# A change to a kernel

A Trainium2 kernel in Tile for eight cores. Each change is traced through the code before it is run; then its result is given, and at the end why.

## The inputs

From the reference program:

~~~python
kernel_name = 'mk_macaron_d2_jaxref_r4_27bbb6'
~~~

The reference program's inputs, by name, type and shape, before any split over the cores:

~~~text
L0_attn_x: bfloat16 [4, 1024, 256]
L0_attn_W: bfloat16 [32, 256]
L0_attn_b: bfloat16 [32]
L0_ffn_w_gate: bfloat16 [704, 256]
L0_ffn_w_up: bfloat16 [704, 256]
L0_ffn_w_down: bfloat16 [256, 704]
L1_attn_w_attn: bfloat16 [768, 256]
L1_attn_b_attn: bfloat16 [768]
L1_attn_w_proj: bfloat16 [256, 256]
L1_attn_b_proj: bfloat16 [256]
L1_ffn_gate_w: bfloat16 [256, 8]
L1_ffn_gate_b: bfloat16 [8]
L1_ffn_sw1: bfloat16 [1, 256, 512]
L1_ffn_sb1: bfloat16 [1, 512]
L1_ffn_sw2: bfloat16 [1, 256, 256]
L1_ffn_sb2: bfloat16 [1, 256]
L1_ffn_rw1: bfloat16 [8, 256, 512]
L1_ffn_rb1: bfloat16 [8, 512]
L1_ffn_rw2: bfloat16 [8, 256, 256]
L1_ffn_rb2: bfloat16 [8, 256]
~~~

## The kernel

This version passes the check below. Parts that the changes do not touch are left out, as marked.

~~~python
from contextlib import ExitStack
import numpy as np
import concourse.bass as bass
from concourse import mybir
from concourse.libnrt import (
    TRN2_NUM_CORES_PER_NODE,
    PhysicalAddress,
    get_dma_mask_from_physical,
    logical_to_physical_core_id,
)
BF = mybir.dt.bfloat16
F16 = mybir.dt.float16
F32 = mybir.dt.float32
I32 = mybir.dt.int32
AF = mybir.ActivationFunctionType
ALU = mybir.AluOpType
AX = mybir.AxisListType
NODE = TRN2_NUM_CORES_PER_NODE
GROUP = [list(range(8))]
BN = 44
WSC = 256.0
XSC = 16.0
HSC = 4.0
def input_shard_spec():
    return {
        "L0_attn_x": (("core_a", "core_b"), None, None),
        "L0_ffn_w_down": (("core_a", "core_b", "hbm"), None),
    }
def _arms():
    same = all(
        logical_to_physical_core_id(i, 0, trn_type="TRN2")
        == logical_to_physical_core_id(i, 1, trn_type="TRN2")
        for i in range(NODE)
    )
    return NODE if same else 4 * NODE
def _route(arm, rank):
    base = arm.logical - arm.logical % 8
    dst = logical_to_physical_core_id(base + rank, arm.node_id_4, trn_type="TRN2")
    pa = PhysicalAddress.from_phys(dst)
    mask = get_dma_mask_from_physical(int(arm) % NODE, dst)
    return pa, mask
def kernel(tc, ins, outs):
    nc = tc.nc
    with ExitStack() as st:
        _Kernel(tc, nc, ins, outs[0], st).run()
class _Kernel:
    def __init__(self, tc, nc, ins, out, st):
        self.rot = 0
        self.tc, self.nc, self.ins, self.out = tc, nc, ins, out
        self.keep = st.enter_context(tc.tile_pool(name="keep", bufs=1))
        self.st = st
        self.dram = st.enter_context(tc.tile_pool(name="dr", bufs=1, space=bass.MemoryType.DRAM))
    def weave(self, tasks):
        done, live = set(), [list(t) for t in tasks]
        while live:
            for t in list(live):
                if not set(t[2]) <= done:
                    continue
# ... lines 59 to 63 left out
                except StopIteration:
                    live.remove(t)
                    done.add(t[0])
    def big(self, name="big"):
        return self.psum.tile([128, 2, 512], F32, name=name, tag="big", bufs=2)
    def cv(self, name="cv"):
        return self.psum.tile([128, 2, 512], F32, name=name, tag="cv", bufs=1)
    def any3(self, name):
        self.rot = (self.rot + 1) % 3
        return self.cv(name) if self.rot == 2 else self.big(name)
    def sm(self, shape=(128, 512), dt=F32, name="sm"):
        return self.psum.tile(list(shape), dt, name=name, tag="sm", bufs=self.nsm)
    def w(self, shape, dt, tag, bufs=2):
        return self.work.tile(list(shape), dt, name=tag, tag=tag, bufs=bufs)
    def k(self, shape, dt, name):
        return self.keep.tile(list(shape), dt, name=name)
    def phase(self, name):
        s = ExitStack()
        self.nsm = 4 if name == "a" else 2
        self.psum = s.enter_context(self.tc.tile_pool(
            name="ps" + name, bufs=2, space=bass.MemoryType.PSUM, reuse_waits="tile"))
        self.kp = s.enter_context(self.tc.tile_pool(name="kp" + name, bufs=1, reuse_waits="tile"))
        self.work = s.enter_context(self.tc.tile_pool(name="wk" + name, bufs=2, reuse_waits="tile"))
        return s
    def kk(self, shape, dt, name):
        return self.kp.tile(list(shape), dt, name=name)
    def load(self):
        nc, ins = self.nc, self.ins
        warm = self.k([1, 8], F32, "warm")
        nc.vector.memset(warm[:], 0.0)
        nc.scalar.activation(warm[:], warm[:], AF.Silu)
        pid = nc.sync.partition_id()
        par = pid % 2
        x = ins["L0_attn_x"]
        self.xin = self.kk([128, 4, 256], BF, "xin")
        wg = ins["L0_ffn_w_gate"][:, :].rearrange("(b j) k -> j b k", j=16)
        wu = ins["L0_ffn_w_up"][:, :].rearrange("(b j) k -> j b k", j=16)
        self.wgu_raw = self.kk([88, 2, 256], BF, "wgu_raw")
        for m, src in enumerate((wg, wu)):
            for i in range(2):
                nc.sync.dma_start(
                    out=self.wgu_raw[i * 44:(i + 1) * 44, m, :],
                    in_=src[bass.ds(pid * 2 + i, 1), :, :].rearrange("o b k -> (o b) k"),
                )
        self.wd_raw = self.kk([128, 176], BF, "wd_raw")
        for a in range(4):
            nc.scalar.dma_start(
                out=self.wd_raw[a * 32:(a + 1) * 32, :],
                in_=ins["L0_ffn_w_down"][:, a * 176:(a + 1) * 176],
            )
        nc.sync.dma_start(
            out=self.xin[:, 0:2, :], in_=x[0, bass.ds(par * 256, 256), :].rearrange("(t p) c -> p t c", p=128)
        )
        nc.sync.dma_start(
            out=self.xin[:, 2:4, :], in_=x[0, bass.ds(768 - par * 256, 256), :].rearrange("(t p) c -> p t c", p=128)
        )
        ident = np.eye(128, dtype=np.float32)
        kk = np.arange(128)[:, None]
        qq = np.arange(128)[None, :]
        mask = ((kk <= qq) & ~((qq % 2 == 1) & (kk == qq - 1))).astype(np.float32)
        flags = np.zeros((2, 128, 4), np.float32)
        for p in range(2):
            flags[p, :, 0] = p
            flags[p, :, 1] = 1 - p
        sel = np.zeros((128, 1024), np.float32)
        for e in range(8):
            sel[e, e * 128:(e + 1) * 128] = 1
        bones = np.zeros((128, 4), np.float32)
        for h in range(4):
            bones[h * 32:h * 32 + 16, h] = 1
        tab = nc.inline_tensor(np.concatenate([ident, mask, bones], 1), name="tab_const")
        ftab = nc.inline_tensor(flags, name="flag_const")
        stab = nc.inline_tensor(sel[:8], name="sel_const")
        tabs = self.kk([128, 260], F32, "tabs")
        nc.scalar.dma_start(out=tabs[:], in_=tab[:, :])
        self.flags = self.k([128, 4], F32, "flags")
        nc.sync.dma_start(
            out=self.flags[:], in_=ftab[bass.ds(par, 1), :, :].rearrange("o p c -> (o p) c")
        )
        self.par, self.npar = self.flags[:, 0:1], self.flags[:, 1:2]
        self.idf = tabs[:, 0:128]
        self.id16 = self.k([128, 128], F16, "id16")
        self.idb = self.k([128, 128], BF, "idb")
        self.mask = self.k([128, 128], BF, "mask")
        self.bones = self.k([128, 4], F16, "bones")
        nc.vector.tensor_copy(self.id16[:], tabs[:, 0:128])
        nc.gpsimd.tensor_copy(self.idb[:], tabs[:, 0:128])
        nc.gpsimd.tensor_copy(self.mask[:], tabs[:, 128:256])
        nc.gpsimd.tensor_copy(self.bones[:], tabs[:, 256:260])
        self.ones = self.k([1, 512], BF, "ones")
        nc.vector.memset(self.ones[:], 1.0)
        self.zrow = self.k([1, 128], BF, "zrow")
        nc.vector.memset(self.zrow[:], 0.0)
        self.nhalf = self.k([128, 8], F32, "nhalf")
        nc.vector.memset(self.nhalf[:], -0.5)
        self.sel = self.k([8, 8, 128], F16, "sel")
        nc.gpsimd.dma_start(out=self.sel[:].rearrange("p a b -> p (a b)"), in_=stab[:, :])
        self.cw_raw = self.kk([32, 256], BF, "cw_raw")
        nc.scalar.dma_start(out=self.cw_raw[:], in_=ins["L0_attn_W"][:, :])
        self.cb = self.k([1, 32], BF, "cb")
        nc.scalar.dma_start(out=self.cb[:], in_=ins["L0_attn_b"][:].unsqueeze(0))
        self.gw = self.k([128, 2, 8], BF, "gw")
# ... lines 166 to 176 left out
        ba = ins["L1_attn_b_attn"]
        nc.sync.dma_start(
            out=self.bpad[:, :, :, 0:16],
            in_=ba[0:512].rearrange("(o g h d) -> o g h d", o=1, g=8, h=4),
        )
        self.bv = self.k([128, 2], BF, "bv")
        nc.sync.dma_start(out=self.bv[:], in_=ba[512:768].rearrange("(c p) -> p c", p=128))
        self.bp = self.k([1, 256], BF, "bp")
        nc.sync.dma_start(out=self.bp[:], in_=ins["L1_attn_b_proj"][:].unsqueeze(0))
        zero = self.kk([128, 324], F16, "zero")
        nc.vector.memset(zero[:], 0.0)
        self.band = []
        for t in range(2):
            b = self.dram.tile([2, 20736], F16, name=f"band{t}")
            nc.scalar.dma_start(out=b[:].rearrange("a (p n) -> (a p) n", n=324), in_=zero[:])
            self.band.append(b)
        self.res = self.k([128, 4, 256], F32, "res")
    def load_late(self):
        nc, ins = self.nc, self.ins
        gate = self.wdn[0:1, 0, 0:1]
        self.w1 = self.k([128, 9, 2, 512], BF, "w1")
# ... lines 198 to 210 left out
        nc.sync.dma_start(out=self.wp_raw[:], in_=ins["L1_attn_w_proj"][:, :].rearrange("(n p) c -> p n c", p=128))
    def ln_stats(self, srcs):
        nc = self.nc
        n = len(srcs)
        mv = self.w([128, n, 2], F32, f"lnmv{n}", 3)
        for i, s in enumerate(srcs):
            st = self.w([128, 6], F32, "lnst", 4)
            nc.vector.bn_stats(st[:], s)
            nc.vector.bn_aggr(mv[:, i], st[:])
        ve = self.w([128, n], F32, f"lnve{n}", 3)
        rs = self.w([128, n], F32, f"lnrs{n}", 3)
        nb = self.w([128, n], F32, f"lnnb{n}", 3)
        nc.gpsimd.tensor_scalar(ve[:], mv[:, :, 1], 1e-5, None, ALU.add)
        nc.gpsimd.tensor_tensor(rs[:], ve[:], self.nhalf[:, 0:n], ALU.pow)
        nc.vector.scalar_tensor_tensor(nb[:], mv[:, :, 0], -1.0, rs[:], ALU.mult, ALU.mult)
        return [(rs[:, i:i + 1], nb[:, i:i + 1]) for i in range(n)]
    def apply(self, dst, src, sb):
        self.nc.scalar.activation(dst, src, AF.Identity, scale=sb[0], bias=sb[1])
    def exp01(self, dst, src, shape):
        nc = self.nc
        t = self.w(shape, F32, f"ex_t{shape[1]}")
        d = self.w(shape, F32, f"ex_d{shape[1]}")
        nc.scalar.activation(t[:], src, AF.Tanh, scale=0.5)
        nc.vector.tensor_scalar(d[:], t[:], -1.0, 1.0, ALU.mult, ALU.add)
        nc.vector.reciprocal(d[:], d[:])
        nc.vector.scalar_tensor_tensor(dst, t[:], 1.0, d[:], ALU.add, ALU.mult)
    def quant(self, src, p, nb, out, tag, floor=1e-12, sc=1.0, nudge=False, veng=None, oeng=None, nt=1):
        nc = self.nc
        veng, oeng = veng or nc.vector, oeng or nc.vector
        def bc(a):
            return a.unsqueeze(1).to_broadcast([p, 16, nb])
# ... lines 242 to 252 left out
        def qt(dt, tg, bufs=2):
            if n <= 256:
                t = self.w([128, 256], dt, tg + "s", bufs)[:, 0:n]
            else:
                t = self.w([128, 704], dt, tg, bufs)[:, 0:n]
            return t.rearrange("p (a b) -> p a b", b=nb)
# ... lines 259 to 271 left out
        def split(a):
            return a if nt == 1 else a.rearrange("p j (t b) -> p j t b", t=nt)
# ... lines 274 to 283 left out
        pt = self.sm((128, 2, 2, 128), F16, "wt")
# ... lines 285 to 298 left out
    def ffn_weights_down(self):
# ... lines 300 to 313 left out
        pt = self.sm((128, 6, 32), F16, "wt")
# ... lines 315 to 321 left out
        with tc.collective(replica_groups=GROUP, shared_outs=[self.wdn[:]], sems=1) as cc:
# ... lines 323 to 326 left out
            cc.wait_inc(cc.sems[0], 16, acquire=[self.wdn[:]])
    def ffn_in(self, src, res):
        nc = self.nc
        (sb,) = self.ln_stats([src])
# ... lines 331 to 335 left out
        pt = self.sm((128, 2, 128), F16, "fxt")
# ... lines 337 to 342 left out
        res.append(xt)
    def ffn_out(self, res, src, dst):
        nc = self.nc
        xt = res[0]
# ... lines 347 to 369 left out
        pt = self.sm((128, 6, 128), F16, "fht")
# ... lines 371 to 385 left out
        nc.vector.scalar_tensor_tensor(dst, po[:], 0.5 / (WSC * HSC), src, ALU.mult, ALU.add)
    def ffn(self, src, dst):
        res = []
        yield from self.ffn_in(src, res)
        yield
        yield from self.ffn_out(res, src, dst)
    def conv_setup(self):
        nc = self.nc
        pt = self.sm((128, 2, 32), BF, "cwt")
        for kc in range(2):
            nc.tensor.transpose(pt[:, kc, :], self.cw_raw[:, kc * 128:(kc + 1) * 128], self.idb[0:32, 0:32])
        self.cwT = self.k([128, 2, 32], BF, "cwT")
        nc.vector.tensor_copy(self.cwT[:], pt[:])
        self.cxn = self.kk([128, 4, 256], F16, "cxn")
        self.halo = self.kk([32, 2, 256], F16, "halo")
    def conv_ln(self, t):
        (sb,) = self.ln_stats([self.res[:, t, :]])
        self.apply(self.cxn[:, t, :], self.res[:, t, :], sb)
        yield
# ... lines 405 to 423 left out
    def conv(self, half):
        nc = self.nc
        xn = self.cxn
        ts = (2 * half, 2 * half + 1)
        pt = self.sm((128, 2, 2, 128), F16, "cxt")
# ... lines 429 to 431 left out
        xT = self.w([128, 2, 2, 128], F16, "cxT")
        nc.scalar.copy(xT[:], pt[:])
        yield
        pl = self.sm((128, 2, 32), F32, "cpl")[:]
# ... lines 436 to 439 left out
        mx = self.w([128, 2], F32, "cmx")
        nc.vector.tensor_reduce(mx[:], pl, op=ALU.max, axis=AX.X)
        lg = self.w([128, 2, 32], F32, "clg")
# ... lines 443 to 446 left out
        sm = self.w([128, 2], F32, "csm")
        nc.vector.tensor_reduce(sm[:], ex[:], op=ALU.add, axis=AX.X)
        rc = self.w([128, 2], F32, "crc")
        nc.vector.reciprocal(rc[:], sm[:])
        wt = self.w([128, 2, 32], F16, "cw")
        nc.vector.tensor_tensor(wt[:], ex[:], rc[:].unsqueeze(2).to_broadcast([128, 2, 32]), ALU.mult)
        b = self.band[half]
        nc.sync.dma_start(out=b[:, 0:128 * 161].rearrange("t (l c) -> l t c", c=161)[:, :, 0:32], in_=wt[:])
        yield
        bd = self.w([128, 2, 160], F16, "cband")
        nc.sync.dma_start(out=bd[:], in_=b[:, 0:128 * 160].rearrange("t (l c) -> l t c", c=160))
        yield
        yield
        pt = self.sm((128, 2, 2, 128), F16, "cbt")
        bT = self.w([128, 2, 2, 128], F16, "cbT")
        for i in range(2):
            nc.tensor.transpose(pt[:, i, 0, :], bd[:, i, 0:128], self.id16[:])
            nc.tensor.transpose(pt[0:32, i, 1, :], bd[:, i, 128:160], self.id16[:])
        nc.scalar.copy(bT[:, :, 0, :], pt[:, :, 0, :])
        nc.vector.tensor_copy(bT[0:32, :, 1, :], pt[0:32, :, 1, :])
        yield
        for i, t in enumerate(ts):
            po = self.sm((128, 256), F32, "cpo")
            nxt = self.halo[:, half, :] if i else xn[0:32, t + 1, :]
            nc.tensor.matmul(po[:], bT[:, i, 0, :], xn[:, t, :], start=True, stop=False)
            nc.tensor.matmul(po[:], bT[0:32, i, 1, :], nxt, start=False, stop=True)
            nc.vector.tensor_tensor(self.res[:, t, :], po[:], self.res[:, t, :], ALU.add)
    def moe_setup(self):
        nc = self.nc
        pt = self.sm((128, 36), BF, "b1t")
        nc.tensor.transpose(pt[:], self.b1_raw[:], self.idb[0:36, 0:36])
        self.b1 = self.k([128, 36], F32, "b1")
        nc.vector.tensor_copy(self.b1[:], pt[:])
    def route(self, ts, xT, cwT):
        nc = self.nc
        n = len(ts)
        sb = self.ln_stats([self.res[:, t, :] for t in ts])
        c1 = self.cv("mt")
        pl = c1[:, 1, 0:n * 8].rearrange("p (t e) -> p t e", t=n)
        for i, t in enumerate(ts):
            xf = self.w([128, 256], F32, "mxf")
            self.apply(xf[:], self.res[:, t, :], sb[i])
            xh = self.w([128, 2, 256], F16, "mxh")
            nc.vector.tensor_copy(xh[:, 0, :], xf[:])
            nc.vector.tensor_tensor(xh[:, 1, :], xf[:], xh[:, 0, :], ALU.subtract)
            pt = self.big("mtt")[:].bitcast(F16)[:, 0, 0:512].rearrange("p (i c t) -> p i c t", i=2, c=2)
            for k in range(2):
                for kc in range(2):
                    nc.tensor.transpose(pt[:, k, kc, :], xh[:, k, kc * 128:(kc + 1) * 128], self.id16[:])
            xl = self.w([128, 2, 128], F16, "mxl")
            nc.scalar.copy(xT[:, :, i * 128:(i + 1) * 128], pt[:, 0])
            nc.vector.tensor_copy(xl[:], pt[:, 1])
            for kc in range(2):
                nc.tensor.matmul(pl[:, i], xT[:, kc, i * 128:(i + 1) * 128], self.gw[:, kc, :], start=kc == 0, stop=False)
                nc.tensor.matmul(pl[:, i], xl[:, kc, :], self.gw[:, kc, :], start=False, stop=False)
            nc.tensor.matmul(pl[:, i], self.ones[:, 0:128], self.gb[:], start=False, stop=True)
        lg = self.w([128, 4, 8], F32, "mlg")[:, 0:n]
        nc.vector.tensor_copy(lg, pl)
        top = self.w([128, 4, 8], F32, "mtop")[:, 0:n]
        for i in range(n):
            nc.vector.max(top[:, i], lg[:, i])
        ls = self.w([128, 4, 8], F32, "mls")[:, 0:n]
        nc.vector.tensor_tensor(ls, lg, top[:, :, 0:1].to_broadcast([128, n, 8]), ALU.subtract)
        ex = self.w([128, 4, 8], F32, "mex")[:, 0:n]
        self.exp01(ex.rearrange("p t e -> p (t e)"), ls.rearrange("p t e -> p (t e)"), [128, n * 8])
        sm = self.w([128, 4], F32, "msm")[:, 0:n]
        nc.vector.tensor_reduce(sm, ex, op=ALU.add, axis=AX.X)
        rc = self.w([128, 4], F32, "mrc")[:, 0:n]
        nc.vector.reciprocal(rc, sm)
        cwm = self.w([128, 4, 8], F32, "mcwm")[:, 0:n]
        nc.vector.tensor_tensor(cwm, lg, top[:, :, 1:2].to_broadcast([128, n, 8]), ALU.is_ge)
        nc.vector.tensor_tensor(ex, ex, rc.unsqueeze(2).to_broadcast([128, n, 8]), ALU.mult)
        cw = self.w([128, 4, 8], F16, "mcw")[:, 0:n]
        nc.vector.tensor_tensor(cw, cwm, ex, ALU.mult)
        pc = c1[:].bitcast(F16)[0:8, 0, 0:n * 128]
        for i in range(n):
            nc.tensor.transpose(pc[:, i * 128:(i + 1) * 128], cw[:, i], self.id16[:])
        nc.vector.tensor_copy(cwT[0:8], pc)
    def moe(self, ts, final, dst):
        nc = self.nc
        n = len(ts)
        N = n * 128
        xT = self.w([128, 2, 512], F16, "mxT", 2)[:, :, 0:N]
        cwT = self.w([9, 512], F16, "mcwT", 2)[:, 0:N]
        nc.gpsimd.memset(cwT, 1.0)
        self.route(ts, xT, cwT)
        na = (n + 1) // 2
        acc = [self.sm((128, 2, 256), F32, "macc") for _ in range(na)]
        for a in acc:
            nc.tensor.matmul(
                a[:].rearrange("p a b -> p (a b)"), self.zrow[:], self.ones[:], start=True, stop=False
            )
        for e in (8, 0, 1, 2, 3, 4, 5, 6, 7):
            h = self.w([128, 2, 512], F16, "mh", 3)
            hs = h if e == 8 else self.w([128, 2, 512], F16, "mhs", 3)
            for j in range(2):
                ps = self.any3("mab")
                for m in range(2):
                    f0 = m * 256 + j * 128
                    for kc in range(2):
                        nc.tensor.matmul(
                            ps[:, m, 0:N], self.w1[:, e, kc, f0:f0 + 128], xT[:, kc, :], start=kc == 0, stop=kc == 1
                        )
                sa = self.w([128, 512], F16, "msa", 4)[:, 0:N]
                nc.scalar.activation(sa, ps[:, 0, 0:N], AF.Silu, bias=self.b1[:, e * 4 + j:e * 4 + j + 1])
                nc.vector.scalar_tensor_tensor(
                    h[:, j, 0:N], ps[:, 1, 0:N], self.b1[:, e * 4 + 2 + j:e * 4 + 3 + j], sa, ALU.add, ALU.mult
                )
                if e < 8:
                    nc.gpsimd.tensor_tensor(hs[:, j, 0:N], h[:, j, 0:N], cbs[:, e, 0:N], ALU.mult)
            if e == 8:
                cbs = self.w([128, 8, 512], F16, "mcbs", 1)
                for g in range(4):
                    pb = self.any3("mcb")
                    for i in range(2):
                        nc.tensor.matmul(
                            pb[:, i, 0:N], self.sel[:, 2 * g + i, :], cwT[0:8, :], start=True, stop=True
                        )
                    nc.scalar.copy(cbs[:, 2 * g:2 * g + 2, 0:N], pb[:, :, 0:N])
            for i in range(n):
                for j in range(2):
                    nc.tensor.matmul(
                        acc[i // 2][:, i % 2, :], hs[:, j, i * 128:(i + 1) * 128], self.w2[:, e, j, :],
                        start=False, stop=False,
                    )
        for i in range(n):
            nc.tensor.matmul(
                acc[i // 2][:, i % 2, :], cwT[:, i * 128:(i + 1) * 128], self.b2[:], start=False, stop=i % 2 == 1,
            )
        for i, t in enumerate(ts):
            nc.vector.scalar_tensor_tensor(
                dst[:, t, :], acc[i // 2][:, i % 2, :], 0.5, self.res[:, t, :], ALU.mult, ALU.add
            )
    def attn_setup(self):
        nc = self.nc
        self.wqk = self.k([128, 2, 8, 128], BF, "wqk")
        nc.gpsimd.memset(self.wqk[:], 0.0)
        self.wv = self.k([128, 2, 256], BF, "wv")
        self.wp = self.k([128, 2, 256], BF, "wp")
        for kc in range(2):
            for i in range(3):
                pt = self.sm((128, 2, 128), BF, "wat")
                for s in range(2):
                    nc.tensor.transpose(pt[:, s, :], self.wa_raw[:, 2 * i + s, kc * 128:(kc + 1) * 128], self.idb[:])
                if i < 2:
                    for s in range(2):
# ... lines 593 to 595 left out
                        )
                else:
                    nc.vector.tensor_copy(self.wv[:, kc, :], pt[:].rearrange("p a b -> p (a b)"))
            pt = self.sm((128, 2, 128), BF, "wat")
            for s in range(2):
                nc.tensor.transpose(pt[:, s, :], self.wp_raw[:, s, kc * 128:(kc + 1) * 128], self.idb[:])
            nc.vector.tensor_copy(self.wp[:, kc, :], pt[:].rearrange("p a b -> p (a b)"))
        self.vaf = self.k([128, 2176], BF, "va")
        nc.gpsimd.memset(self.vaf[:].bitcast(I32), 0x3F803F80)
        self.va = self.vaf[:].rearrange("p (a b c) -> p a b c", a=8, b=16)
        pt = self.sm((128, 8), F32, "wab")
        for g in range(8):
            nc.tensor.matmul(
                pt[:, g:g + 1], self.bpad[:, g].rearrange("p h d -> p (h d)"), self.ones[:, 0:1], start=True, stop=True
            )
        self.bqk = self.k([128, 8], F32, "bqk")
        nc.vector.tensor_copy(self.bqk[:], pt[:])
        bvb = self.k([128, 2, 128], BF, "bvb")
        nc.vector.tensor_copy(bvb[:], self.bv[:].unsqueeze(2).to_broadcast([128, 2, 128]))
        po = self.sm((128, 256), F32, "wpb")
        nc.tensor.matmul(po[:], self.ones[:, 0:128], self.bp[:], start=True, stop=False)
        for kc in range(2):
            nc.tensor.matmul(po[:], bvb[:, kc, :], self.wp[:, kc, :], start=False, stop=kc == 1)
        self.bpb = self.k([128, 256], F32, "bpb")
        nc.vector.tensor_copy(self.bpb[:], po[:])
    def proj_qk(self, dst, g8, xT, n):
        nc = self.nc
        ps = self.any3("qk")
        for kc in range(2):
            nc.tensor.matmul(ps[:, 0, 0:n], self.wqk[:, kc, g8, :], xT[:, kc, :], start=kc == 0, stop=kc == 1)
        nc.vector.tensor_scalar(dst, ps[:, 0, 0:n], self.bqk[:, g8:g8 + 1], None, ALU.add)
    def proj_v(self, slot, xT):
        nc = self.nc
        ps = self.any3("v")
        for kc in range(2):
            nc.tensor.matmul(ps[:, 0, 0:256], xT[:, kc, :], self.wv[:, kc, :], start=kc == 0, stop=kc == 1)
        nc.vector.tensor_copy(self.va[:, slot, :, 0:16], ps[:, 0, 0:256].rearrange("p (h d) -> p h d", d=16))
    def attention(self):
        nc, tc = self.nc, self.tc
        xT = self.kk([128, 2, 512], F16, "axT")
        sb = self.ln_stats([self.res[:, t, :] for t in range(4)])
        for t in range(4):
            xn = self.w([128, 256], F16, "axn")
            self.apply(xn[:], self.res[:, t, :], sb[t])
            pt = self.sm((128, 2, 128), F16, "axt")
            for kc in range(2):
                nc.tensor.transpose(pt[:, kc, :], xn[:, kc * 128:(kc + 1) * 128], self.id16[:])
            nc.scalar.copy(xT[:, :, t * 128:(t + 1) * 128], pt[:])
        peer = self.kk([128, 2, 512], F16, "apeer")
        with tc.collective(replica_groups=GROUP, shared_outs=[peer[:]], sems=1, stream="pair") as cc:
            for arm in tc.SwitchCoreId([mybir.EngineType.Pool], n=_arms()):
                pa, m = _route(arm, (arm.logical % 8) ^ 1)
                cc.remote_dma(
                    peer[:].rearrange("p a b -> p (a b)"), xT[:].rearrange("p a b -> p (a b)"),
                    remote_sem=cc.sems[0], pid=pa.pnc, routing_id=pa.rid, dma_engine_mask=m,
                )
                cc.wait_inc(cc.sems[0], bin(m).count("1"), acquire=[peer[:]])
        q = self.kk([128, 4, 512], F16, "aq")
        kx = self.kk([128, 4, 1024], F16, "ak")
        for g in range(4):
            self.proj_qk(q[:, g, :], g, xT[:], 512)
            self.proj_qk(kx[:, g, 0:512], 4 + g, xT[:], 512)
        for t in range(4):
            self.proj_v(t, xT[:, :, t * 128:(t + 1) * 128])
        pk = self.kk([128, 2, 512], F16, "apk")
        tmp = self.w([128, 2, 256], F16, "atmp", 1)
        nc.vector.tensor_copy(pk[:, :, 0:256], peer[:, :, 0:256])
        nc.vector.tensor_scalar(tmp[:], peer[:, :, 0:256], self.par, None, ALU.mult)
        nc.vector.scalar_tensor_tensor(pk[:, :, 256:512], peer[:, :, 256:512], self.npar, tmp[:], ALU.mult, ALU.add)
        for g in range(4):
            self.proj_qk(kx[:, g, 512:1024], 4 + g, pk[:], 512)
        for t in range(4):
            self.proj_v(4 + t, pk[:, :, t * 128:(t + 1) * 128])
        qx = self.kk([128, 4, 256], F16, "aqx")
        tm2 = self.w([128, 4, 256], F16, "atm2", 1)
        nc.vector.tensor_scalar(tm2[:], q[:, :, 0:256], self.par, None, ALU.mult)
        nc.vector.scalar_tensor_tensor(qx[:], q[:, :, 256:512], self.npar, tm2[:], ALU.mult, ALU.add)
        y = self.kk([128, 4, 4, 4, 16], F16, "ay")
        for t in range(4):
            nc.gpsimd.tensor_tensor(self.res[:, t, :], self.res[:, t, :], self.bpb[:], ALU.add)
        slots = (
            (q, 0, 0, 0, True),
            (q, 256, 256, 2, True),
            (q, 256, 0, 2, False),
            (q, 256, 512, 2, False),
            (qx, 0, 768, 4, False),
        )
        yps = {}
        def open_group(g):
            yp = self.sm((128, 6, 4, 17), F32, "yp")
            nc.tensor.matmul(
                yp[:].rearrange("p t h d -> p (t h d)"), self.zrow[:], self.ones[:, 0:408], start=True, stop=False
            )
            yps[g] = yp
        def score(g, which):
            yp = yps[g]
            for si in which:
                qt, q0, k0, yt, diag = slots[si]
                for hp in range(2):
                    ps = self.any3("s")
                    for i in range(2):
                        r = (hp * 2 + i) * 32
                        nc.tensor.matmul(
                            ps[:, i, 0:256], kx[r:r + 32, g, k0:k0 + 128], qt[r:r + 32, g, q0:q0 + 256],
                            start=True, stop=True,
                        )
                        if diag:
                            nc.tensor.matmul(
                                ps[:, i, 256:384], kx[r:r + 32, g, k0 + 128:k0 + 256],
                                qt[r:r + 32, g, q0 + 128:q0 + 256], start=True, stop=True,
                            )
                        else:
                            nc.tensor.matmul(
                                ps[:, i, 256:512], kx[r:r + 32, g, k0 + 128:k0 + 256],
                                qt[r:r + 32, g, q0:q0 + 256], start=True, stop=True,
                            )
                    n = 384 if diag else 512
                    p = self.w([128, 2, 512], BF, "ap", 4)
                    nc.scalar.activation(p[:, :, 0:n], ps[:, :, 0:n], AF.Exp, scale=0.25)
                    if diag:
                        pm = p[:].rearrange("p h (b q) -> p h b q", q=128)[:, :, 0:3:2, :]
                        mb = self.mask[:].unsqueeze(1).to_broadcast([128, 2, 128])
                        for i in range(2):
                            nc.vector.tensor_tensor(pm[:, i], pm[:, i], mb, ALU.mult)
                    for i in range(2):
                        h = hp * 2 + i
                        parts = ((0, 0, 0), (0, 1, 128), (1, 1, 256)) if diag else (
                            (0, 0, 0), (0, 1, 128), (1, 0, 256), (1, 1, 384))
                        for kt, qi, c in parts:
                            fin = si == 4 and h == 3 and kt == 1 and qi == 1
                            nc.tensor.matmul(
                                yp[:, yt + qi, h, :], p[:, i, c:c + 128], self.va[:, k0 // 128 + kt, g * 4 + h, :],
                                start=False, stop=fin,
                            )
        def close(g):
            yp = yps[g]
            yc = self.w([128, 4, 4, 17], F32, "yc")
            yx = self.w([128, 2, 4, 17], F32, "yx")
            nc.vector.tensor_copy(yx[:], yp[:, 4:6])
            nc.vector.scalar_tensor_tensor(yc[:, 0:2], yx[:], self.par, yp[:, 0:2], ALU.mult, ALU.add)
            nc.vector.scalar_tensor_tensor(yc[:, 2:4], yx[:], self.npar, yp[:, 2:4], ALU.mult, ALU.add)
            rc = self.w([128, 4, 4], F32, "yrc")
            nc.vector.reciprocal(rc[:], yc[:, :, :, 16])
            nc.vector.tensor_tensor(
                y[:, :, g], yc[:, :, :, 0:16], rc[:].unsqueeze(3).to_broadcast([128, 4, 4, 16]), ALU.mult
            )
        open_group(0)
        score(0, (0, 1, 2))
        open_group(1)
        score(1, (0, 1, 2))
        score(0, (3, 4))
        close(0)
        score(1, (3, 4))
        close(1)
        for g in (2, 3):
            open_group(g)
            score(g, (0, 1, 2, 3, 4))
            close(g)
        for t in range(4):
            pt = self.sm((128, 2, 128), F16, "yt")
            yf = y[:, t].rearrange("p g h d -> p (g h d)")
            for kc in range(2):
                nc.tensor.transpose(pt[:, kc, :], yf[:, kc * 128:(kc + 1) * 128], self.id16[:])
            yT = self.w([128, 2, 128], F16, "yT")
            nc.vector.tensor_copy(yT[:], pt[:])
            po = self.sm((128, 256), F32, "ypo")
            for kc in range(2):
                nc.tensor.matmul(po[:], yT[:, kc, :], self.wp[:, kc, :], start=kc == 0, stop=kc == 1)
            nc.vector.tensor_tensor(self.res[:, t, :], po[:], self.res[:, t, :], ALU.add)
    def run(self):
        nc, tc = self.nc, self.tc
        ph = self.phase("a")
        self.load()
        x, r = self.xin, self.res
        xa = [[] for _ in range(4)]
        self.weave([("w", self.ffn_weights(), (), 0), ("d", self.ffn_weights_down(), (), 1)]
                   + [(f"x{t}", self.ffn_in(x[:, t, :], xa[t]), (), 2 + i) for i, t in enumerate((0, 2, 1, 3))])
        self.load_late()
        self.conv_setup()
        def late():
            yield
            self.moe_setup()
            self.attn_setup()
        tasks = []
        for i, t in enumerate((0, 2, 1, 3)):
            tasks.append((f"f{t}", self.ffn_out(xa[t], x[:, t, :], r[:, t, :]), (), i))
        for t in (0, 2, 1, 3):
            tasks.append((f"l{t}", self.conv_ln(t), (f"f{t}",), 0))
        tasks.append(("swap", self.halo_swap(), ("l0", "l2"), 0))
        tasks.append(("c0", self.conv(0), ("l0", "l1", "swap"), 0))
        tasks.append(("c1", self.conv(1), ("l2", "l3", "swap"), 0))
        for t in range(4):
            tasks.append((f"g{t}", self.ffn(r[:, t, :], r[:, t, :]), (f"c{t // 2}",), t % 2))
        tasks.append(("late", late(), ("c1",), 6))
        self.weave(tasks)
        ph.close()
        ph = self.phase("b")
        self.moe((0, 1, 2, 3), False, r)
        self.attention()
        self.ob = self.kk([128, 4, 256], BF, "ob")
        gat = self.kk([128, 8, 4, 256], BF, "gat")
        nc.gpsimd.memset(gat[:].rearrange("p a b c -> p (a b c)").bitcast(F32), 0.0)
        self.moe((0, 1, 2, 3), True, self.ob)
        with tc.collective(replica_groups=GROUP, shared_outs=[gat[:]], sems=1, stream="fin") as cc:
            for arm in tc.SwitchCoreId([mybir.EngineType.Pool], n=_arms()):
                rank = arm.logical % 8
                pa, m = _route(arm, 0)
                cc.remote_dma(
                    gat[:, rank].rearrange("p a b -> p (a b)"), self.ob[:].rearrange("p a b -> p (a b)"),
                    remote_sem=cc.sems[0], pid=pa.pnc, routing_id=pa.rid, dma_engine_mask=m,
                )
                if rank == 0:
                    tot = 0
                    base = arm.logical - arm.logical % 8
                    me = int(arm) % NODE
                    for r in range(8):
                        src = logical_to_physical_core_id(base + r, arm.node_id_4, trn_type="TRN2")
                        tot += bin(get_dma_mask_from_physical(src, me)).count("1")
                    cc.wait_inc(cc.sems[0], tot, acquire=[gat[:]])
        for r in range(8):
            b, par = r // 2, r % 2
            for half, start in ((0, par * 256), (1, 768 - par * 256)):
                eng = nc.sync if half == 0 else nc.scalar
                eng.dma_start(
                    out=self.out[b, start:start + 256, :].rearrange("(t p) c -> p t c", p=128),
                    in_=gat[:, r, half * 2:half * 2 + 2, :],
                )
        ph.close()
~~~

## The check

Each version is built for the chip and then run in the instruction-level simulator with its race detector on. The run must end, and the outputs must be finite and agree with the reference within bounds. A version can fail by a data race, a semaphore race, a deadlock, NaN or inf, wrong values, a read of memory that it has not written, or a refusal by the build. The simulator fills memory that was never written with NaN and refuses most reads of bytes that still belong to an earlier tile. Tile gives a tile its slot at its first write; tiles of one tag take their slots in the order in which the code first writes them, while other ready work may be reordered; a deadlock over slots is found when the kernel is built. The race detector takes semaphore waits and drains, with what follows from them, as order. Queue order serves between TensorE's matmuls and transposes, except in the row-tile case below; on another engine it does not order a compute instruction's write after an earlier compute instruction's read, whatever the distance. It also counts as data races, when nothing orders them, two engines on one PSUM bank and 32-partition quadrant, reads included; two matmuls from different row tiles of one tiling mode into one bank and quadrant; and two Pool instructions in which different Q7 cores both read or both write the same 16 partitions, the cores being counted from each operand's start partition. A wait on an engine's compute instruction covers its earlier compute instructions. Most reads of SBUF or PSUM bytes last written under another tensor's name are refused, padding included.

## Change 1, to the kernel above

~~~diff
--- before.py
+++ after.py
@@ -46,6 +46,7 @@
 class _Kernel:
     def __init__(self, tc, nc, ins, out, st):
         self.rot = 0
+        self.flip = False
         self.tc, self.nc, self.ins, self.out = tc, nc, ins, out
         self.keep = st.enter_context(tc.tile_pool(name="keep", bufs=1))
         self.st = st
@@ -94,6 +95,7 @@
         nc.scalar.activation(warm[:], warm[:], AF.Silu)
         pid = nc.sync.partition_id()
         par = pid % 2
+        self.parreg = par
         x = ins["L0_attn_x"]
         self.xin = self.kk([128, 4, 256], BF, "xin")
         wg = ins["L0_ffn_w_gate"][:, :].rearrange("(b j) k -> j b k", j=16)
@@ -145,15 +147,16 @@
         self.id16 = self.k([128, 128], F16, "id16")
         self.idb = self.k([128, 128], BF, "idb")
         self.mask = self.k([128, 128], BF, "mask")
-        self.bones = self.k([128, 4], F16, "bones")
+        self.bones = self.k([128, 4], BF, "bones")
         nc.vector.tensor_copy(self.id16[:], tabs[:, 0:128])
         nc.gpsimd.tensor_copy(self.idb[:], tabs[:, 0:128])
         nc.gpsimd.tensor_copy(self.mask[:], tabs[:, 128:256])
         nc.gpsimd.tensor_copy(self.bones[:], tabs[:, 256:260])
         self.ones = self.k([1, 512], BF, "ones")
         nc.vector.memset(self.ones[:], 1.0)
-        self.zrow = self.k([1, 128], BF, "zrow")
-        nc.vector.memset(self.zrow[:], 0.0)
+        self.zmat = self.k([128, 128], BF, "zmat")
+        nc.vector.memset(self.zmat[:], 0.0)
+        self.zrow = self.zmat[0:1, :]
         self.nhalf = self.k([128, 8], F32, "nhalf")
         nc.vector.memset(self.nhalf[:], -0.5)
         self.sel = self.k([8, 8, 128], F16, "sel")
@@ -477,15 +480,15 @@
         nc.tensor.transpose(pt[:], self.b1_raw[:], self.idb[0:36, 0:36])
         self.b1 = self.k([128, 36], F32, "b1")
         nc.vector.tensor_copy(self.b1[:], pt[:])
-    def route(self, ts, xT, cwT):
+    def route_x(self, ts, xT, acc):
         nc = self.nc
         n = len(ts)
-        sb = self.ln_stats([self.res[:, t, :] for t in ts])
-        c1 = self.cv("mt")
-        pl = c1[:, 1, 0:n * 8].rearrange("p (t e) -> p t e", t=n)
+        pl = self.cv("mt")[:, 1, 0:n * 8].rearrange("p (t e) -> p t e", t=n)
+        lg = self.w([128, 4, 8], F32, "mlg")[:, 0:n]
         for i, t in enumerate(ts):
+            (sb,) = self.ln_stats([self.res[:, t, :]])
             xf = self.w([128, 256], F32, "mxf")
-            self.apply(xf[:], self.res[:, t, :], sb[i])
+            self.apply(xf[:], self.res[:, t, :], sb)
             xh = self.w([128, 2, 256], F16, "mxh")
             nc.vector.tensor_copy(xh[:, 0, :], xf[:])
             nc.vector.tensor_tensor(xh[:, 1, :], xf[:], xh[:, 0, :], ALU.subtract)
@@ -493,15 +496,21 @@
             for k in range(2):
                 for kc in range(2):
                     nc.tensor.transpose(pt[:, k, kc, :], xh[:, k, kc * 128:(kc + 1) * 128], self.id16[:])
-            xl = self.w([128, 2, 128], F16, "mxl")
+            xl = self.w([128, 2, 128], F16, "mxl", 4)
             nc.scalar.copy(xT[:, :, i * 128:(i + 1) * 128], pt[:, 0])
             nc.vector.tensor_copy(xl[:], pt[:, 1])
+            for _ in range(3):
+                nc.tensor.matmul(
+                    acc[0][:].rearrange("p a b -> p (a b)"), self.zmat[:], self.w1[:, 8, 0, :], start=False, stop=False
+                )
             for kc in range(2):
                 nc.tensor.matmul(pl[:, i], xT[:, kc, i * 128:(i + 1) * 128], self.gw[:, kc, :], start=kc == 0, stop=False)
                 nc.tensor.matmul(pl[:, i], xl[:, kc, :], self.gw[:, kc, :], start=False, stop=False)
             nc.tensor.matmul(pl[:, i], self.ones[:, 0:128], self.gb[:], start=False, stop=True)
-        lg = self.w([128, 4, 8], F32, "mlg")[:, 0:n]
         nc.vector.tensor_copy(lg, pl)
+        return lg
+    def route_w(self, lg, n):
+        nc = self.nc
         top = self.w([128, 4, 8], F32, "mtop")[:, 0:n]
         for i in range(n):
             nc.vector.max(top[:, i], lg[:, i])
@@ -518,10 +527,7 @@
         nc.vector.tensor_tensor(ex, ex, rc.unsqueeze(2).to_broadcast([128, n, 8]), ALU.mult)
         cw = self.w([128, 4, 8], F16, "mcw")[:, 0:n]
         nc.vector.tensor_tensor(cw, cwm, ex, ALU.mult)
-        pc = c1[:].bitcast(F16)[0:8, 0, 0:n * 128]
-        for i in range(n):
-            nc.tensor.transpose(pc[:, i * 128:(i + 1) * 128], cw[:, i], self.id16[:])
-        nc.vector.tensor_copy(cwT[0:8], pc)
+        return cw
     def moe(self, ts, final, dst):
         nc = self.nc
         n = len(ts)
@@ -529,13 +535,14 @@
         xT = self.w([128, 2, 512], F16, "mxT", 2)[:, :, 0:N]
         cwT = self.w([9, 512], F16, "mcwT", 2)[:, 0:N]
         nc.gpsimd.memset(cwT, 1.0)
-        self.route(ts, xT, cwT)
         na = (n + 1) // 2
         acc = [self.sm((128, 2, 256), F32, "macc") for _ in range(na)]
         for a in acc:
             nc.tensor.matmul(
-                a[:].rearrange("p a b -> p (a b)"), self.zrow[:], self.ones[:], start=True, stop=False
-            )
+                a[:].rearrange("p a b -> p (a b)"), self.zrow, self.ones[:], start=True, stop=False
+            )
+        lg = self.route_x(ts, xT, acc)
+        cw = self.route_w(lg, n)
         for e in (8, 0, 1, 2, 3, 4, 5, 6, 7):
             h = self.w([128, 2, 512], F16, "mh", 3)
             hs = h if e == 8 else self.w([128, 2, 512], F16, "mhs", 3)
@@ -556,6 +563,10 @@
                     nc.gpsimd.tensor_tensor(hs[:, j, 0:N], h[:, j, 0:N], cbs[:, e, 0:N], ALU.mult)
             if e == 8:
                 cbs = self.w([128, 8, 512], F16, "mcbs", 1)
+                pc = self.any3("mct")[:].bitcast(F16)[0:8, 0, 0:n * 128]
+                for i in range(n):
+                    nc.tensor.transpose(pc[:, i * 128:(i + 1) * 128], cw[:, i], self.id16[:])
+                nc.vector.tensor_copy(cwT[0:8], pc)
                 for g in range(4):
                     pb = self.any3("mcb")
                     for i in range(2):
@@ -623,7 +634,11 @@
         ps = self.any3("qk")
         for kc in range(2):
             nc.tensor.matmul(ps[:, 0, 0:n], self.wqk[:, kc, g8, :], xT[:, kc, :], start=kc == 0, stop=kc == 1)
-        nc.vector.tensor_scalar(dst, ps[:, 0, 0:n], self.bqk[:, g8:g8 + 1], None, ALU.add)
+        self.flip = not self.flip
+        if self.flip:
+            nc.vector.tensor_scalar(dst, ps[:, 0, 0:n], self.bqk[:, g8:g8 + 1], None, ALU.add)
+        else:
+            nc.scalar.activation(dst, ps[:, 0, 0:n], AF.Identity, bias=self.bqk[:, g8:g8 + 1])
     def proj_v(self, slot, xT):
         nc = self.nc
         ps = self.any3("v")
@@ -652,24 +667,27 @@
                 cc.wait_inc(cc.sems[0], bin(m).count("1"), acquire=[peer[:]])
         q = self.kk([128, 4, 512], F16, "aq")
         kx = self.kk([128, 4, 1024], F16, "ak")
-        for g in range(4):
+        qx = self.kk([128, 4, 256], F16, "aqx")
+        pk = self.kk([128, 2, 512], F16, "apk")
+        sq = self.kk([128, 12, 512], BF, "asq")
+        def own(g):
             self.proj_qk(q[:, g, :], g, xT[:], 512)
             self.proj_qk(kx[:, g, 0:512], 4 + g, xT[:], 512)
-        for t in range(4):
-            self.proj_v(t, xT[:, :, t * 128:(t + 1) * 128])
-        pk = self.kk([128, 2, 512], F16, "apk")
-        tmp = self.w([128, 2, 256], F16, "atmp", 1)
-        nc.vector.tensor_copy(pk[:, :, 0:256], peer[:, :, 0:256])
-        nc.vector.tensor_scalar(tmp[:], peer[:, :, 0:256], self.par, None, ALU.mult)
-        nc.vector.scalar_tensor_tensor(pk[:, :, 256:512], peer[:, :, 256:512], self.npar, tmp[:], ALU.mult, ALU.add)
-        for g in range(4):
+            nc.gpsimd.tensor_tensor(sq[:, g], q[:, g, :], q[:, g, :], ALU.mult)
+            nc.gpsimd.tensor_tensor(sq[:, 4 + g], kx[:, g, 0:512], kx[:, g, 0:512], ALU.mult)
+        def other(g):
             self.proj_qk(kx[:, g, 512:1024], 4 + g, pk[:], 512)
-        for t in range(4):
-            self.proj_v(4 + t, pk[:, :, t * 128:(t + 1) * 128])
-        qx = self.kk([128, 4, 256], F16, "aqx")
-        tm2 = self.w([128, 4, 256], F16, "atm2", 1)
-        nc.vector.tensor_scalar(tm2[:], q[:, :, 0:256], self.par, None, ALU.mult)
-        nc.vector.scalar_tensor_tensor(qx[:], q[:, :, 256:512], self.npar, tm2[:], ALU.mult, ALU.add)
+            nc.gpsimd.tensor_tensor(sq[:, 8 + g], kx[:, g, 512:1024], kx[:, g, 512:1024], ALU.mult)
+            tm2 = self.w([128, 256], F16, "atm2", 2)
+            nc.vector.tensor_scalar(tm2[:], q[:, g, 0:256], self.par, None, ALU.mult)
+            nc.vector.scalar_tensor_tensor(qx[:, g, :], q[:, g, 256:512], self.npar, tm2[:], ALU.mult, ALU.add)
+        def blend():
+            tmp = self.w([128, 2, 256], F16, "atmp", 1)
+            nc.vector.tensor_copy(pk[:, :, 0:256], peer[:, :, 0:256])
+            nc.vector.tensor_scalar(tmp[:], peer[:, :, 0:256], self.par, None, ALU.mult)
+            nc.vector.scalar_tensor_tensor(
+                pk[:, :, 256:512], peer[:, :, 256:512], self.npar, tmp[:], ALU.mult, ALU.add
+            )
         y = self.kk([128, 4, 4, 4, 16], F16, "ay")
         for t in range(4):
             nc.gpsimd.tensor_tensor(self.res[:, t, :], self.res[:, t, :], self.bpb[:], ALU.add)
@@ -684,7 +702,7 @@
         def open_group(g):
             yp = self.sm((128, 6, 4, 17), F32, "yp")
             nc.tensor.matmul(
-                yp[:].rearrange("p t h d -> p (t h d)"), self.zrow[:], self.ones[:, 0:408], start=True, stop=False
+                yp[:].rearrange("p t h d -> p (t h d)"), self.zrow, self.ones[:, 0:408], start=True, stop=False
             )
             yps[g] = yp
         def score(g, which):
@@ -739,18 +757,37 @@
             nc.vector.tensor_tensor(
                 y[:, :, g], yc[:, :, :, 0:16], rc[:].unsqueeze(3).to_broadcast([128, 4, 4, 16]), ALU.mult
             )
+        own(0)
+        for t in range(4):
+            self.proj_v(t, xT[:, :, t * 128:(t + 1) * 128])
         open_group(0)
         score(0, (0, 1, 2))
+        own(1)
         open_group(1)
         score(1, (0, 1, 2))
+        blend()
+        other(0)
+        for t in range(4):
+            self.proj_v(4 + t, pk[:, :, t * 128:(t + 1) * 128])
         score(0, (3, 4))
         close(0)
+        other(1)
+        own(2)
+        other(2)
         score(1, (3, 4))
         close(1)
-        for g in (2, 3):
-            open_group(g)
-            score(g, (0, 1, 2, 3, 4))
-            close(g)
+        own(3)
+        other(3)
+        open_group(2)
+        score(2, (0, 1, 2, 3, 4))
+        close(2)
+        bad = self.guard(sq)
+        open_group(3)
+        score(3, (0, 1, 2, 3, 4))
+        close(3)
+        flag = nc.values_load(bad[0:1, 0:1], min_val=0, max_val=1)
+        with tc.If(flag != 0):
+            self.safe_attention(q, kx, y)
         for t in range(4):
             pt = self.sm((128, 2, 128), F16, "yt")
             yf = y[:, t].rearrange("p g h d -> p (g h d)")
@@ -762,6 +799,71 @@
             for kc in range(2):
                 nc.tensor.matmul(po[:], yT[:, kc, :], self.wp[:, kc, :], start=kc == 0, stop=kc == 1)
             nc.vector.tensor_tensor(self.res[:, t, :], po[:], self.res[:, t, :], ALU.add)
+    def guard(self, sq):
+        nc = self.nc
+        gp = self.any3("gd")
+        gm = gp[:, 0, 0:192].rearrange("p (i t h) -> p i t h", i=12, t=4)
+        for i in range(12):
+            for t in range(4):
+                nc.tensor.matmul(gm[:, i, t], sq[:, i, t * 128:(t + 1) * 128], self.bones[:], start=True, stop=True)
+        mx = self.w([128, 2], F32, "gmx", 1)
+        nc.vector.tensor_reduce(mx[:, 0:1], gp[:, 0, 0:64], op=ALU.max, axis=AX.X)
+        nc.vector.tensor_reduce(mx[:, 1:2], gp[:, 0, 64:192], op=ALU.max, axis=AX.X)
+        for i in range(2):
+            nc.tensor.transpose(gp[0:1, 1, i * 128:(i + 1) * 128], mx[:, i:i + 1], self.idf)
+        m1 = self.w([1, 2], F32, "gm1", 1)
+        nc.vector.tensor_reduce(
+            m1[:], gp[0:1, 1, 0:256].rearrange("p (i t) -> p i t", i=2), op=ALU.max, axis=AX.X
+        )
+        pr = self.w([1, 1], F32, "gpr", 1)
+        nc.vector.tensor_tensor(pr[:], m1[:, 0:1], m1[:, 1:2], ALU.mult)
+        bad = self.w([1, 1], I32, "gbad", 1)
+        nc.vector.tensor_scalar(bad[:], pr[:], (4.0 * 75.0) ** 2, None, ALU.is_ge)
+        return bad
+    def safe_attention(self, q, kx, y):
+        nc = self.nc
+        low = np.arange(256)
+        causal = (low[None, :] <= low[:, None]) & ~((low[:, None] % 2 == 1) & (low[None, :] == low[:, None] - 1))
+        vis = np.zeros((2, 512, 1024), bool)
+        for p in range(2):
+            vis[p, 0:256, 0:256] = causal
+            vis[p, 256:512, 256:512] = causal
+            vis[p, 256:512, 0:256] = True
+            vis[p, 256:512, 512:768] = True
+            vis[p, (256 if p == 0 else 0):(512 if p == 0 else 256), 768:1024] = True
+        table = nc.inline_tensor(np.where(vis, 0, -1e30).astype(np.float32), name="vis_const")
+        for t in range(4):
+            mk = self.w([128, 1024], F32, "zmask", 1)
+            nc.sync.dma_start(
+                out=mk[:],
+                in_=table[bass.ds(self.parreg, 1), t * 128:(t + 1) * 128, :].rearrange("o p c -> (o p) c"),
+            )
+            for h in range(16):
+                g, r = h // 4, (h % 4) * 32
+                ps = self.big("zs")
+                for i in range(2):
+                    nc.tensor.matmul(
+                        ps[:, i, :], q[r:r + 32, g, t * 128:(t + 1) * 128], kx[r:r + 32, g, i * 512:(i + 1) * 512],
+                        start=True, stop=True,
+                    )
+                sc = self.w([128, 1024], F32, "zsc", 1)
+                nc.vector.tensor_tensor(sc[:], ps[:].rearrange("p a b -> p (a b)"), mk[:], ALU.add)
+                mx = self.w([128, 1], F32, "zmx", 2)
+                nc.vector.tensor_reduce(mx[:], sc[:], op=ALU.max, axis=AX.X)
+                nc.vector.tensor_scalar(mx[:], mx[:], -0.25, None, ALU.mult)
+                p = self.w([128, 1024], BF, "zp", 1)
+                nc.scalar.activation(p[:], sc[:], AF.Exp, scale=0.25, bias=mx[:])
+                pt = self.sm((128, 8, 128), BF, "zpt")
+                for c in range(8):
+                    nc.tensor.transpose(pt[:, c, :], p[:, c * 128:(c + 1) * 128], self.idb[:])
+                pT = self.w([128, 8, 128], BF, "zpT", 1)
+                nc.vector.tensor_copy(pT[:], pt[:])
+                yp = self.sm((128, 17), F32, "zy")
+                for c in range(8):
+                    nc.tensor.matmul(yp[:], pT[:, c, :], self.va[:, c, h, :], start=c == 0, stop=c == 7)
+                rc = self.w([128, 1], F32, "zrc", 2)
+                nc.vector.reciprocal(rc[:], yp[:, 16:17])
+                nc.vector.tensor_scalar(y[:, t, g, h % 4, :], yp[:, 0:16], rc[:], None, ALU.mult)
     def run(self):
         nc, tc = self.nc, self.tc
         ph = self.phase("a")
~~~

### Trace

1. Hunks in order.
 - `__init__`: `self.flip`, a Python flag.
 - `load`: `self.parreg = par`; `bones` F16 → BF; `zrow` becomes row 0 of the new `zmat` [128,128] BF.
 - `route` is split into `route_x` and `route_w`: per-tile `ln_stats`, `mxl` 2 → 4 buffers, three zero matmuls per tile into `acc[0]`, and the `cw` transposes moved out.
 - `moe`: `acc` (tag `sm`) opens before routing; `pc` becomes an `any3` tile after the e=8 products.
 - `proj_qk`: alternates VectorE and ScalarE.
 - `attention`: `own`/`other`/`blend` interleave with scores; adds `asq` [128,12,512] BF.
 - New `guard` (tags `gmx`, `gm1`, `gpr`, `gbad`), `values_load`, `tc.If`, and `safe_attention` (tags `zmask` to `zrc`).

2. `zmat`: does anything read it unwritten? `nc.vector.memset(self.zmat[:], 0.0)` writes all 128 rows, and it sits in `keep`, which lives for the whole kernel. The filler multiplies it by `self.w1[:, 8, 0, :]`, [128,512] BF, whose load is left out; e=8 already uses that block. The output is 512 fp32, one bank.

3. Do the fillers disturb the accumulators? `acc[0]` is opened by the `zrow` matmul with `start=True`, which writes 0 over 512 columns and sets their bits. Each filler has `start=False` and adds 0·w1 = 0. For n=4, 4·3 = 12 fillers add nothing. `acc[1]` gets none. The sum is unchanged.

4. Slots in `moe`: `nsm` is 2 in phase b, and na=2 takes both `sm` slots before routing. Does routing need a third? `route_x` uses `cv` (one slot) and `big` (two slots) only; `route_w` uses no PSUM. `pl` is finished by `nc.vector.tensor_copy(lg, pl)` before any `any3` tile of the expert loop is written. `pc` takes a `big` or `cv` slot, is copied to `cwT[0:8]`, and comes before the `mcb` matmuls that read `cwT[0:8]`. No cycle appears.

5. Is `cwT` or `cbs` read early? The first reader of `cwT` is the `mcb` matmul, after `nc.vector.tensor_copy(cwT[0:8], pc)`. Row 8 holds the memset's 1.0. `cbs` is first read at e=0, after e=8 filled it. At e=8, `hs = h`, so no weighting is needed. These close.

6. `ln_stats` with one source uses `lnmv1` and kin with 3 buffers; each pair is consumed by `apply` in the same trip. Tile i=0 and i=3 behave alike. `lg` is written after the loop and returned.

7. Attention order: does any score read K, V or Q not yet produced? `own(0)` and `proj_v(0..3)` precede `score(0,(0,1,2))`, but slot si=2 uses k0=0 and si=0,1 use k0=0 and 256, all own halves. `blend()` precedes `other(0)`; `other(0)` writes `kx[:,0,512:1024]` and `qx[:,0,:]`; `proj_v(4..7)` precedes `score(0,(3,4))`. `other(1)` precedes `score(1,(3,4))`. Groups 2 and 3 have `own` and `other` before `open_group`. Values exist in order.

8. `sm` slots in attention: `yp` for groups 0 and 1 hold both until `close(0)` and `close(1)`. Between them `own`, `other` and `proj_v` use `any3` only. `open_group(2)` follows both closes. No slot deadlock.

9. `proj_qk` on ScalarE reads PSUM and writes SBUF with a [128,1] bias: legal. GpSimd squares read `q` and `kx` in SBUF, not PSUM: legal.

10. `guard` matmuls: `sq[:, i, t*128:...]` is stationary BF [128,128], `bones` BF [128,4], output `gm[:, i, t]` [128,4]. 12·4·4 = 192 columns of bank 0. i=0..3 are q (0:64), i=4..11 are k (64:192), matching the two reductions. `bones` is in `keep`.

11. `guard` transposes: `nc.tensor.transpose(gp[0:1, 1, ...], mx[:, i:i + 1], self.idf)`. Who owns `self.idf`? In `load`: `self.idf = tabs[:, 0:128]`, and `tabs = self.kk([128, 260], F32, "tabs")`. `kk` allocates from `self.kp`, which `phase("a")` entered as pool `kpa`. The diff moves `bones` and `zmat` but leaves `tabs` in `kk`. The other identities, `id16` and `idb`, use `self.k`.

12. Is that memory still live at `guard`? `run` does `self.weave(tasks)`, `ph.close()`, then `ph = self.phase("b")`; `attention` and `guard` run in phase b. So `kpa` is closed and `tabs` (1040 bytes per partition) is released. Are its bytes reused? `kpb` and `wkb` open after the release. In `kpb` alone, `axT` 2 KiB, `apeer` 2, `aq` 4, `ak` 8, `aqx` 2, `apk` 2, `asq` 12 are written before the guard's transposes, 32 KiB. `tabs` comes early in `kpa`, after `xin` 2 KiB, `wgu_raw` 1 KiB and `wd_raw` 352 bytes, about 3.4 KiB in. If `kpb` starts where `kpa` did, `apeer` or `aq` lies over it. The work tiles of two MoE and attention parts cover more. Exact placement is the builder's, but a reused region is expected.

13. Could a line rescue it? No copy of `tabs` into `keep` under `idf` is printed; `load` is partly left out, but the `self.idf` line itself is visible. The transposes run unconditionally, outside `tc.If`, on every core. Even if the bytes were not refused, a non-identity operand would corrupt the maxima.

14. Remaining places. `safe_attention`: `zpt` is 8·128 BF = 2 KiB, one bank; `zs` is two banks. Its `sm` and `big` tiles follow released ones, and its mask DMA uses the SP value `parreg`. It runs only if the flag is set. Its z tiles add about 12 KiB, and `asq` 12 KiB; total space cannot be fully formed from the printed lines. The Trainium skill does not say how `values_load` behaves.

15. Weighing: the reordering closes. The surviving fault is the phase-a `tabs` read by phase b's `guard` on every schedule. The forecast is a refused read of bytes belonging to another tile; a refusal at build for using a released tile is the lesser alternative.

Verdict before the run: it reads memory that it has not written, or goes out of bounds (chance of passing: 6 in 100).

### Result

The version deadlocked.

~~~text
concourse.bass_interp.DeadlockException: Deadlock detected!
Tile axt_2731 (needed by I-2732, InstMatmult from kernel.py::657) is waiting for a slot of tag 'sm' of pool 'psb' (bufs=2); all of that tag's slots are held by axt_2719, axt_2725.
If the tiles on a line above must be live at the same time, raise bufs= for their tag or give some of them another tag.
Core 0, ins I-2249, BassTilePoolBoundary (release boundary of pool kpa) from kernel.py::893 deadlocked waiting for instruction I-4420, InstMatmult from kernel.py::813 to complete in instruction I-2249
Core 0, ins I-2249, BassTilePoolBoundary (release boundary of pool kpa) from kernel.py::893 deadlocked waiting for instruction I-4421, InstMatmult from kernel.py::813 to complete in instruction I-2249
Core 0, ins I-2249, BassTilePoolBoundary (release boundary of pool kpa) from kernel.py::893 deadlocked waiting for instruction I-7804, BassTileRelease from test.py::544 to start in instruction I-2249
Core 0, ins I-2254, BassTilePoolBoundary (alloc boundary of pool kpb) from kernel.py::86 deadlocked waiting for instruction I-2249, BassTilePoolBoundary (release boundary of pool kpa) from kernel.py::893 to start in instruction I-2254
Core 0, ins I-2722, InstTensorCopy from kernel.py::658 deadlocked waiting for instruction I-2254, BassTilePoolBoundary (alloc boundary of pool kpb) from kernel.py::86 to complete in instruction I-2722
Core 0, ins I-2728, InstTensorCopy from kernel.py::658 deadlocked waiting for instruction I-2254, BassTilePoolBoundary (alloc boundary of pool kpb) from kernel.py::86 to complete in instruction I-2728
Core 0, ins I-2733, InstMatmult from kernel.py::657 deadlocked waiting for instruction I-2732, InstMatmult from kernel.py::657 to start in instruction I-2733
Core 0, ins I-2734, InstTensorCopy from kernel.py::658 deadlocked waiting for instruction I-2733, InstMatmult from kernel.py::657 to complete in instruction I-2734
[cut]
~~~

## Trying a fix

Steps 11 and 12 name it: `tabs` belongs to `kpa`, whose release boundary I-2249 waits for guard's transposes I-4420 and I-4421 (line 813). These come behind `kpb`'s boundary I-2254, as do the copies at line 658, so `axt_2719` and `axt_2725` keep both `sm` slots.

~~~diff
--- before.py
+++ after.py
@@ -137,5 +137,5 @@
         ftab = nc.inline_tensor(flags, name="flag_const")
         stab = nc.inline_tensor(sel[:8], name="sel_const")
-        tabs = self.kk([128, 260], F32, "tabs")
+        tabs = self.k([128, 260], F32, "tabs")
         nc.scalar.dma_start(out=tabs[:], in_=tab[:, :])
         self.flags = self.k([128, 4], F32, "flags")
~~~

With `tabs` in `keep`, the phase a pool no longer waits for `guard`, so its boundary can clear before `axT` is written. Phase a holds the same bytes; phase b gains 1040 per partition, which the printed tiles appear to leave room for. What remains is what the deadlock may have hidden: `values_load`, the `tc.If` body with its `z` tiles and `parreg`, and the new squares and guard matmuls. None shows a fault in the printed lines. Chance of passing: 86 in 100.

The patched version passed the check.

The pass confirms that the pool lifetime of `tabs` was the fault, and that the builder had room for the 1040 bytes per partition which phase b gains; the patched version was not run on a chip. The patch cures the fault for the check and gives up no part of the change. The printed code shows no second place to mend. The pass does not show whether the drawn inputs set the flag, so the body of `safe_attention` may be unexecuted.

## Why change 1 failed

A tile's release depends on all its accessors, and those of an alias such as `self.idf` count as accessors of `tabs`. A pool that opens over a closed pool's space waits for that release. The two transposes in `guard` need `mx`, which comes through `gm` from `sq`, the tile `asq` of `kpb`. So `kpa` waited for instructions that need `kpb`, and `kpb` waited for `kpa`.

Nothing in `kpb` could then be written. The copies into `axT` are the first victims in the message, and the slot line about `sm` is a consequence: more `bufs=` would leave the cycle in place.

Before the change no printed phase-b line reads `idf`, so nothing printed tied the release of `tabs` to phase b. `keep` is open for the whole kernel, so a tile there has no release between the phases for `kpb` to wait on.

On a chip. The build stops while the instructions are being ordered, so no program exists and nothing reaches a chip.

The trace in hindsight. Steps 11 and 12 found the right lines. Step 12 went wrong with "So `kpa` is closed and `tabs` (1040 bytes per partition) is released." It assumed that `ph.close()` frees the bytes at that point of the text. The bytes stay held until the last accessor is done, so reuse waits. Following the transposes back to the pool of their input shows the cycle, with no placement of bytes needed.

Step 13's "a non-identity operand would corrupt the maxima" and step 15's refused read fall with it. Step 15's lesser alternative falls too: the build did stop, but over a cycle of waits, not over the use of a released tile. Step 11's "The diff moves `bones` and `zmat`" is inexact: `bones` was in `keep` before and only its dtype changes, and `zmat` is a new tile there. Steps 4 and 8 counted the slots within phase b but asked about tags, not about the boundary between pools. The space that step 14 left open was enough in the patched version.

To carry over. When a change adds an access to a tile, or to a name aliasing one, in a later phase, check that its pool is still open there. If not, ask whether the access depends on a pool that waits for that one's release, which is a deadlock, not a stale read.
